# A change to a kernel

A Trainium2 kernel in raw Bass. Each change is traced through the code before it is run; then its result is given, and at the end why.

## The inputs

From the reference program:

~~~python
kernel_name = 'mk_recurrent_d1_jaxref_r4_0fa64e'
~~~

The reference program's inputs, by name, type and shape:

~~~text
L0_attn_x: float32 [8, 512, 256]
L0_attn_Wq: float32 [256, 256]
L0_attn_Wk: float32 [256, 256]
L0_attn_Wv: float32 [256, 256]
L0_attn_Wo: float32 [256, 256]
L0_attn_Wf: float32 [16, 256]
L0_attn_delta: float32 [16]
L0_attn_norm_weight: float32 [256]
L0_ffn_gate_w: float32 [8, 256]
L0_ffn_w_gate: float32 [8, 1024, 256]
L0_ffn_w_up: float32 [8, 1024, 256]
L0_ffn_w_down: float32 [8, 256, 1024]
~~~

## The kernel

This version passes the check below. Parts that the changes do not touch are left out, as marked.

~~~python
from contextlib import ExitStack
import numpy as np
import concourse.bass as bass
from concourse import mybir
ALU = mybir.AluOpType
ACT = mybir.ActivationFunctionType
AX = mybir.AxisListType
F32 = mybir.dt.float32
F32R = mybir.dt.float32r
I32 = mybir.dt.int32
U32 = mybir.dt.uint32
P = 128
B, N, D = 8, 512, 256
H, HD = 16, 16
E, I = 8, 1024
CAP = N // E * 2
TPB = N // P
NT = B * TPB
KD = D // P
NL = E + H
NLP = 32
HH = H // KD
G4 = 4
NG = H // G4
PAIR = 2 * HD
NPAIR = H // 2
MI = I // P
BW = 2 * KD * P + D
HALF = 2
HI, LO = 0, 1
PASSES = [(HI, HI), (HI, LO), (LO, HI)]
LN_EPS, RMS_EPS = 1e-5, 1e-6
TOPK_ROUND = 8
# ... lines 34 to 37 left out
def build(nc, x, w_attn, w_logit, delta, norm_w, w_experts, out):
# ... lines 39 to 45 left out
    with ExitStack() as whole:
        def sb_in(stack):
            return lambda name, shape, dt=F32: stack.enter_context(nc.sbuf_tensor(name, shape, dt))
        def ps_in(stack):
            return lambda name, shape: stack.enter_context(nc.psum_tensor(name, shape, F32))
        def sems_in(stack):
            def make(*names):
                made = [stack.enter_context(nc.semaphore(n)) for n in names]
                return made if len(made) > 1 else made[0]
            return make
        def pair_in(stack):
            make = sems_in(stack)
# ... lines 58 to 61 left out
        ident = sb("ident", [P, P])
# ... lines 63 to 75 left out
        xg, small, y_sb = sb("xg", [P, TPB, D]), sb("small", [P, TPB * D]), sb("y_sb", [P, TPB, D])
# ... lines 77 to 91 left out
        tri, ones, after = (consts[:, n * P:(n + 1) * P] for n in range(1, 4))
# ... lines 93 to 113 left out
def normalise(nc, stage, x_tiles, xn_tiles, w_attn, w_logit, delta, norm_w, ident, tri, ones, after, delta_row,
              logits, x_all, xn_stored, stat, w_in, attn_w, attn_raw, norm_col, arena, fixed):
    stack, sb, ps, sem, pair = stage
# ... lines 117 to 121 left out
    with stack:
# ... lines 123 to 140 left out
        with nc.Block() as block:
# ... lines 142 to 154 left out
            def _(pool):
# ... lines 156 to 177 left out
                def finish_root(p):
                    r = PARTS[p]
                    pool.wait_ge(root, p + 1)
                    for k in range(2):
                        at = 10 * p + 4 * k
# ... lines 183 to 209 left out
            def _(act):
# ... lines 211 to 228 left out
                def scaled(half):
                    act.wait_ge(nw, 10)
                    for t in range(2 * half, 2 * half + 2):
                        ins = act.activation(x_all[:, t, :], x_all[:, t, :], ACT.Identity,
                                             scale=rstd[:, t:t + 1], bias=shift[:, t:t + 1])
                    ins.then_inc(xn_done, 1)
# ... lines 235 to 317 left out
            def _(pe):
                pe.wait_ge(consts, 7)
                def turn(i):
# ... lines 321 to 327 left out
                    for k in range(KD):
                        for t in range(TPB):
                            tile = b % B * TPB + t
                            mm = pe.transpose(t_ps[s][:, k, t * P:(t + 1) * P], x_all[:, tile, k * P:(k + 1) * P], ident[:, :])
                    mm.then_inc(t_done[s], 1)
                def project(b):
# ... lines 334 to 338 left out
                    for k in range(KD):
                        for t in range(TPB):
                            mm = pe.matmul(l_ps[s][t * NLP:(t + 1) * NLP, 0:P], wc[:, k, :],
                                           raw_t[b % HELD][:, k, t * P:(t + 1) * P],
                                           start=(k == 0), stop=(k == KD - 1), skip_group_check=True)
                    mm.then_inc(l_done[s], 1)
                def turn_back(b):
                    pe.wait_ge(l_read[b % 2], b // 2 + 1)
                    pe.transpose(lt_ps[:, b * TPB:(b + 1) * TPB, :].rearrange("p t n -> p (t n)"), l_sb[b % 2][:, :],
                                 ident[:, :]).then_inc(l_turned, 1)
                pe.wait_ge(wl_in, 16)
                for k in range(KD):
                    mm = pe.matmul(l_ps[1][:, P:P + NLP], ones[:, :], wl[:, k, :], start=(k == 0), stop=(k == KD - 1))
                mm.then_inc(summed, 1)
# ... lines 353 to 359 left out
def top_step(dve, topk, n, aff_t, top_val, top_at):
    r, step = n // 3, n % 3
    at = slice(r * TOPK_ROUND, (r + 1) * TOPK_ROUND)
    if n:
        dve.wait_ge(topk, n)
    if step == 0:
        dve.max(top_val[:, at], aff_t[:, :]).then_inc(topk, 1)
    elif step == 1:
        dve.max_index(top_at[:, at], top_val[:, at], aff_t[:, :]).then_inc(topk, 1)
    else:
        dve.match_replace(aff_t[:, :], top_val[:, at], aff_t[:, :], -1.0).then_inc(topk, 1)
def mixed(nc, stage, x, out, xn_dram, qk_dram, lb_tiles, s_dram, ffn_dram, w_experts, d_out, ident, tri, ones,
          after, delta_row, logits, qs0, qs1, e_row, xg, small, y_sb, x_all, xn_stored, stat,
          attn_in, attn_raw, norm_col, dec_more, dec_last, ahead, aff_t, top_val, top_at, top_idx, top_rev, batch_base, neg_lb, exp_rest, exp_tot,
          attn_w, wo_r, w_r, hid_r, xgt, topk, arena, fixed):
    stack, sb, ps, sem, pair = stage
# ... lines 376 to 378 left out
    K_PART, Q_PART = (HI, HI, LO), (HI, LO, HI)
    LOADS = 3 + 3 * 2
    SB = TPB * NG
# ... lines 382 to 388 stand in the diff
    GATE, UP, DOWN = 0, KD * P, 2 * KD * P
    ROUNDS = CAP // TOPK_ROUND
    TOP_STEPS = 3 * ROUNDS - 1
    MASKED = -1e30
# ... lines 393 to 408 stand in the diff
        if u % SB not in PLACES[place]:
            return None
        kind, later, m = PLACES[place][u % SB]
        b = u // SB + later
        return (kind, b, m) if 0 <= b < B else None
    order = {job: n for n, job in enumerate(FIRST)}
    for u in range(LAST):
        for where in PLACES:
            if job_of(where, u):
                order[job_of(where, u)] = len(order)
# ... lines 419 to 426 left out
    with stack:
# ... lines 428 to 471 left out
        up_ps = [ps(f"up_ps{s}", [P, 512]) for s in range(2)]
# ... lines 473 to 494 left out
        def a_of(t):
            return a_more if t < FREE and t % 2 else a_ps[:, :, :]
        def free_at(job):
            n = order[job]
            if n < len(FIRST):
                return max(0, n - 2)
            return n if bank_of(job) is m_ps else 0
        m_done, m_read, merge = sem("m_done"), sem("m_read"), sem("merge")
        soft, aff_exp, aff_turned = sem("soft"), sem("aff_exp"), sem("aff_turned")
        chain, a_step, lb_summed, rest_summed = pair("chain"), pair("a_step"), sem("lb_summed"), sem("rest_summed")
        tot_set, lb_turned, t_hi = sem("tot_set"), sem("lb_turned"), sem("t_hi")
        xn_done, shift_done, v_hi, v_lo = [sem(f"xn_done{b}") for b in range(B)], sem("shift_done"), sem("v_hi"), sem("v_lo")
        wo_scaled, wo_hi, wo_lo = sem("wo_scaled"), sem("wo_hi"), sem("wo_lo")
        xt_in, row_in, masked = pair("xt_in"), sem("row_in"), sem("masked")
        lb_in = [sem(f"lb_in{n}") for n in range(4)]
        st_in, qk_out, qk_th, qk_hi, lo_done = pair("st_in"), pair("qk_out"), sem("qk_th"), sem("qk_hi"), sem("lo_done")
        e_done, a_done, a_read, av_done = sem("e_done"), sem("a_done"), sem("a_read"), sem("av_done")
        row_exp, qs_done, inter_done = sem("row_exp"), sem("qs_done"), sem("inter_done")
        s_step, o_sq, o_hi, o_lo = sem("s_step"), sem("o_sq"), sem("o_hi"), sem("o_lo")
        s_out, sq_added, sq_summed = pair("s_out"), sem("sq_added"), sem("sq_summed")
        zero_set, zeroed, base_set = sem("zero_set"), sem("zeroed"), sem("base_set")
        w_in, w_hi, w_lo = pair("w_in"), sem("w_hi"), sem("w_lo")
        gathered, x_hi, scattered, y_read = sem("gathered"), sem("x_hi"), sem("scattered"), sem("y_read")
        g_done, sg_done, t_done = sem("g_done"), sem("sg_done"), sem("t_done")
        up_done, h_done, hh_done, hl_done, dn_done = (sem("up_done"), sem("h_done"), sem("hh_done"),
                                                      sem("hl_done"), sem("dn_done"))
        r_step, x_in, s_in = sem("r_step"), sem("x_in"), sem("s_in")
        f_in, g2_done, c_step, o_done, o_out = sem("f_in"), sem("g2_done"), sem("c_step"), sem("o_done"), sem("o_out")
# ... lines 523 to 529 stand in the diff
            @block.sync
            def _(sp):
                def store_xn(b):
# ... lines 533 to 536 left out
                def load_x(b):
                    sp.wait_ge(xn_stored[b], 16)
                    sp.wait_ge(m_done, order["v", b - 2, 1] + 1)
                    for k in range(KD):
# ... lines 541 to 551 stand in the diff
                                         .broadcast_to([HH, HD, P])).then_inc(row_in, 16)
                def load_lb(n):
                    if n >= 4:
                        sp.wait_ge(e_done, 2 * n - (2 if n >= 6 else 6))
                    sp.dma_start(lb_of(n), lb_tiles[n // 2, n % 2 * HH:(n % 2 + 1) * HH, :].unsqueeze(0)
                                 .broadcast_to([P, HH, P])).then_inc(lb_here(n)[0], 16)
                def load_weights(n):
                    if n >= 2:
                        sp.wait_ge(w_lo, n - 1)
                    sp.dma_start(w_raw[n % 2][:, :], w_experts[n // MI, n % MI, :, :]).then_inc(w_in[n % 2], 16)
                def store_part(b, i):
                    n = 4 * b + i
                    sp.wait_ge(lo_done, n + 1)
                    if i == 0 and b >= 2:
                        sp.wait_ge(st_in[1], 16 * LOADS * 2 * (b - 1))
                    which, m = (K, i) if i < 2 else (Q, i - 2)
                    sp.dma_start(qk_dram[b % 2, which, :, m * P:(m + 1) * P, :].rearrange("l p n -> p l n"),
                                 f32(qk_r[n % 2][:, :, :])).then_inc(qk_out[n % 2], 16)
# ... lines 570 to 574 left out
                def load_stacks(ch):
# ... lines 576 to 584 left out
                    for g in range(3):
                        rows = qk_dram[b % 2, Q, Q_PART[g], :, cols].rearrange("(r p) n -> p r n", p=PAIR)
                        for h in range(2):
                            at = PAIR * g + HD * h
                            sp.dma_start(f32(q_st[s][at:at + HD, :, h, :]), rows[h * HD:(h + 1) * HD, :, :])\
                              .then_inc(st_in[s], 16)
                def store_s(ch):
                    sp.wait_ge(m_read, order["y", ch // TPB, ch % TPB] + 1)
# ... lines 593 to 608 left out
                def store_lb(p):
                    sp.wait_ge(lb_turned, 2 * p + 2)
                    sp.dma_start(lb_tiles.rearrange("(g t) h n -> (t h) g n", g=TPB)[:, GROUPS[p], :], lbt[p])\
                      .then_inc(d_out, 16)
                zero_rows = ffn_dram.rearrange("(p n) d -> p (n d)", p=P)
                for n in range(2):
                    load_weights(n)
                store_part(0, 0)
                store_lb(0)
                store_part(0, 1)
                sp.wait_ge(d_out, 16)
                sp.wait_ge(chain[0], CHAIN)
                for n in range(4):
                    load_lb(n)
                store_part(0, 2)
# ... lines 624 to 637 stand in the diff
                        store_xn(XN_STORES[u])
                    if u == AHEAD + 1:
                        sp.wait_ge(zero_set, 1)
                    if AHEAD + 1 <= u < AHEAD + 1 + B // 2:
# ... lines 642 to 652 stand in the diff
                        for n in range(B // 2):
                            fetch_s(n)
                    if 10 <= at <= 13 and b + 1 < B:
                        store_part(b + 1, at - 10)
                    if u % NG == 0 and u >= NG and u // NG + 1 < NT and (u // NG + 1) % TPB:
                        load_stacks(u // NG + 1)
                    if at == SB - 2 and b + 1 < B:
# ... lines 660 to 662 left out
                    if u == TS:
# ... lines 664 to 667 left out
                        sp.wait_ge(e_done, TS)
                        sp.wait_ge(m_done, order["x", E - 1, 3] + 1)
# ... lines 670 to 674 left out
                    if u == TS + 3:
                        fetch_s(B - 1)
                        sp.wait_ge(scattered, 16 * TPB * (2 * E - 1))
# ... lines 678 to 685 stand in the diff
                for n in range(F_EARLY, B):
                    sp.wait_ge(last_out[n - F_EARLY], 16)
                    fetch_f(n)
# ... lines 689 to 692 left out
            def _(pool):
# ... lines 694 to 697 left out
                def low(n):
                    pool.wait_ge(w_hi, n + 1)
                    pool.tensor_tensor(w_r[:, n % MI, LO, :], w_raw[n % 2][:, :], f32(w_r[:, n % MI, HI, :]),
                                       ALU.subtract).then_inc(w_lo, 1)
                def gather(e, half):
                    pool.wait_ge(topk, TOP_STEPS + 2)
                    if e == 0:
                        for b in range(half * TPB, (half + 1) * TPB):
                            pool.wait_ge(xn_stored[b], 16)
                    if half == 1:
                        pool.wait_ge(m_done, order["x", e, 1] + 1)
                    elif e >= 1:
                        pool.wait_ge(m_done, order["x", e - 1, 3] + 1)
                    for t in range(TPB):
                        b = half * TPB + t
                        pool.indirect_dma_start(
                            out=xg[:, t, :], out_offset=None, in_=xn_dram[0:(half + 1) * TPB * N, :],
                            in_offset=bass.IndirectOffsetOnAxis(ap=idx_all[:, e, b:b + 1], axis=0))\
                            .then_inc(gathered, 16)
                def scatter(n):
                    e, half = n // HALVES, n % HALVES
                    pool.wait_ge(y_read, 2 * n + 2)
                    if n == 0:
                        pool.wait_ge(zeroed, 16 * B)
                    for t in range(TPB):
                        b = half * TPB + t
                        pool.indirect_dma_start(
# ... lines 725 to 727 left out
                            .then_inc(last_out[t] if n == 2 * E - 1 else scattered, 16)
                def scaled(b):
                    for t in range(b * TPB, (b + 1) * TPB):
                        ins = pool.tensor_scalar(x_all[:, t, :], x_all[:, t, :], mv[:, t, 0:1], rstd[:, t:t + 1],
                                                 ALU.subtract, ALU.mult)
                    ins.then_inc(xn_done[b], 1)
# ... lines 734 to 736 left out
                def gates_sum(p):
                    pool.wait_ge(attn_in[2], 32)
                    shape = [P, PART[p].stop - PART[p].start, H]
                    pool.tensor_tensor(z[p], logits[:, PART[p], E:NL], delta_row[:, :].unsqueeze(1).broadcast_to(shape),
# ... lines 741 to 789 left out
                for n in range(FREE // 2):
                    mask(n)
                pool.wait_ge(wo_hi, 1)
                pool.tensor_tensor(wo_r[:, LO, :, :], attn_raw[:, 3, :, :], f32(wo_r[:, HI, :, :]),
                                   ALU.subtract).then_inc(wo_lo, 1)
                for u in range(LAST):
                    n = u - AHEAD
                    if u % 2 == 0 and FREE - 2 <= u < TS - 2:
# ... lines 798 to 804 left out
                    if n % MI == 1 and n > 1:
                        scatter(n // MI - 1)
                    if u % SB == SB - 1 and u // SB + 1 < E:
                        gather(u // SB + 1, 0)
                    if u % SB == (MI if u >= SB else 11) and u // SB < E:
# ... lines 810 to 816 stand in the diff
                    pool.wait_ge(last_out[t], 16)
            @block.scalar
            def _(act):
                def evacuate(job):
                    kind, b, m = job
                    n = order[job]
                    bank = bank_of(job)
                    if kind in ("k", "q"):
                        act.wait_ge(m_done, n + 1)
                        if 1 <= n < len(FIRST):
                            act.wait_ge(m_read, n)
                        act.activation(th[:, :], bank[:, :], ACT.Tanh, scale=0.5).then_inc(qk_th, 1)
                    elif kind == "v":
                        act.wait_ge(m_done, n + 1)
                        act.activation(v_pad[:, 2 * m:2 * m + 2, :, 0:3:2, :].rearrange("p c r s d -> p (c r) s d"),
                                       bank[:, :].rearrange("p (r s d) -> p r s d", s=2, d=HD), ACT.Copy)\
                           .then_inc(m_read, 1)
                    elif kind == "x":
                        half, kk = m // 2, m % 2
                        act.wait_ge(m_done, n + 1)
# ... lines 837 to 839 left out
                        if b >= 1:
                            act.wait_ge(up_done, (b - 1) * STEPS + (half + 1) * MI)
                        act.activation(xgt[:, HI, kk, half * 512:(half + 1) * 512], bank[:, :], ACT.Copy)\
                           .then_inc(x_hi, 1)
                    elif kind == "t":
                        at = slice(m * D, (m + 1) * D)
                        act.wait_ge(m_done, n + 1)
                        act.activation(xt[b % 2][:, HI, :, at], bank[:, :].rearrange("p (k n) -> p k n", k=KD), ACT.Copy)\
                           .then_inc(t_hi, 1)
                    elif kind == "y":
                        ch = b * TPB + m
                        act.wait_ge(m_done, n + 1)
                        if ch >= 2:
                            act.wait_ge(s_out[ch % 2], 16 * (ch // 2))
                        act.activation(s_sb[ch % 2], m_ps[:, 0:D], ACT.Copy).then_inc(m_read, 1)
                def split(job):
                    kind, b, m = job
                    if kind in ("k", "q"):
                        n = 4 * b + IQ[kind, m]
                        whole = k_f if kind == "k" else qs[b % 2]
                        act.wait_ge(m_read, order[job] + 1)
                        if n >= 2:
                            act.wait_ge(qk_out[n % 2], 16 * (n // 2))
                        act.activation(qk_r[n % 2][:, HI, :], whole[:, m, :], ACT.Copy).then_inc(qk_hi, 1)
                def decays(t):
# ... lines 865 to 868 left out
                    if t >= FREE:
                        act.wait_ge(av_done, (t - (FREE if t < FREE + DECS else DECS)) // NG + 1)
# ... lines 871 to 874 left out
                    ins.then_inc(e_done, 1)
# ... lines 876 to 882 left out
                def o_halves(ch):
                    act.wait_ge(av_done, ch + 1)
                    if ch >= 1:
                        act.wait_ge(m_done, order["y", (ch - 1) // TPB, (ch - 1) % TPB] + 1)
                    act.activation(sq, o_both, ACT.Square).then_inc(o_sq, 1)
                    act.activation(ot[:, HI, :, :], o_both, ACT.Copy).then_inc(o_hi, 1)
# ... lines 889 to 894 stand in the diff
                        for b in UNDER[n]:
                            act.wait_ge(xn_stored[b], 16)
                    if e >= 1:
                        act.wait_ge(dn_done, (e - 1) * STEPS + MI + m + 1)
                    act.activation(w_r[:, m, HI, :], w_raw[n % 2][:, :], ACT.Copy).then_inc(w_hi, 1)
# ... lines 900 to 922 left out
                def scaled(b):
                    if b >= 4:
                        act.wait_ge(shift_done, 2)
                    for t in range(b * TPB, (b + 1) * TPB):
                        ins = act.activation(x_all[:, t, :], x_all[:, t, :], ACT.Identity,
                                             scale=rstd[:, t:t + 1], bias=shift[:, t:t + 1])
                    ins.then_inc(xn_done[b], 1)
                def out_weights():
# ... lines 931 to 934 left out
                    act.activation(wo_r[:, HI, :, :], attn_raw[:, 3, :, :], ACT.Copy).then_inc(wo_hi, 1)
# ... lines 936 to 947 left out
                act.activation(attn_w[:, HI, 2, :, :], attn_raw[:, 2, :, :], ACT.Copy).then_inc(v_hi, 1)
# ... lines 949 to 965 left out
                for u in range(LAST):
                    n = u - AHEAD
                    first, second = job_of("gate", u), job_of("down", u)
# ... lines 969 to 975 left out
                    if u % NG == 0 and NG <= u <= TS:
                        o_halves(u // NG - 1)
                    if u < FREE - DECS:
# ... lines 979 to 987 stand in the diff
                    if 0 <= n < XS:
                        act.wait_ge(h_done, n + 1)
                        if n == 0:
                            act.wait_ge(av_done, 2)
                        if n >= 2:
                            act.wait_ge(dn_done, n - 1)
# ... lines 994 to 1000 stand in the diff
                        split(second)
                    if u == TS + 2:
# ... lines 1003 to 1006 left out
                for f in range(B):
# ... lines 1008 to 1011 left out
                    elif f >= 2:
# ... lines 1013 to 1015 left out
            def _(dve):
                def evacuate(job):
                    kind, b, m = job
                    n = order[job]
                    bank = bank_of(job)
                    if kind in ("k", "q"):
                        whole = k_f if kind == "k" else qs[b % 2]
                        dve.wait_ge(qk_th, 4 * b + IQ[kind, m] + 1)
                        dve.scalar_tensor_tensor(out=whole[:, m, :], in0=th[:, :], scalar=1.0, in1=bank[:, :],
# ... lines 1025 to 1030 stand in the diff
                            out=kds[m % 2].rearrange("p k (h d) -> p k h d", d=HD),
                            in0=m_ps[:, 0:D].rearrange("p (k h d) -> p k h d", k=KD, d=HD), scalar=0.5,
                            in1=spread(exp_rest[:, b * TPB + m, :].rearrange("p (k h) -> p k h", k=KD), HD),
                            op0=ALU.mult, op1=ALU.mult)\
                           .then_inc(m_read, 1)
                    elif kind == "u":
                        advance(b, m, n)
                    elif kind == "x":
                        half, kk = m // 2, m % 2
                        dst = slice(half * 512, (half + 1) * 512)
                        dve.wait_ge(x_hi, 4 * b + m + 1)
                        dve.tensor_tensor(xgt[:, LO, kk, dst], bank[:, :], f32(xgt[:, HI, kk, dst]), ALU.subtract)\
                           .then_inc(m_read, 1)
                    elif kind == "t":
                        at = slice(m * D, (m + 1) * D)
                        dve.wait_ge(t_hi, 2 * (b - 1) + m + 1)
                        dve.tensor_tensor(xt[b % 2][:, LO, :, at], bank[:, :].rearrange("p (k n) -> p k n", k=KD),
                                          f32(xt[b % 2][:, HI, :, at]), ALU.subtract).then_inc(m_read, 1)
                    elif kind == "top":
                        dve.wait_ge(m_done, n + 1)
                        dve.wait_ge(base_set, 1)
                        dve.wait_ge(chain[1], 1)
                        dve.tensor_copy(qs1[:, 0, 4 * B * E:8 * B * E], m_ps[:, 0:4 * B * E]).then_inc(m_read, 1)
                        dve.wait_ge(m_read, n + 1)
# ... lines 1055 to 1066 left out
                def advance(b, c, n):
                    pairs = block_mask[:, :, :, :].rearrange("p j s d -> p (j s d)").unsqueeze(1).broadcast_to([P, KD, P])
                    new = m_ps[:, 0:D].rearrange("p (k n) -> p k n", k=KD)
                    at = 3 * b + c
                    dve.wait_ge(m_done, n + 1)
                    dve.wait_ge(inter_done, at)
                    if c == 0:
                        dve.tensor_tensor(state, new, pairs, ALU.mult).then_inc(m_read, 1)
# ... lines 1075 to 1078 left out
                    dve.wait_ge(m_read, order["u", b, c - 1] + 1)
# ... lines 1080 to 1103 left out
                def gated(n):
                    e, half = n // HALVES, n % HALVES
# ... lines 1106 to 1115 left out
                def combine(f):
# ... lines 1117 to 1121 left out
                    for t in range(TPB):
                        at = slice(t * D, (t + 1) * D)
# ... lines 1124 to 1142 left out
                def scaled(b):
                    for t in range(b * TPB, (b + 1) * TPB):
                        ins = dve.tensor_scalar(x_all[:, t, :], x_all[:, t, :], mv[:, t, 0:1], rstd[:, t:t + 1],
                                                ALU.subtract, ALU.mult)
                    ins.then_inc(xn_done[b], 1)
# ... lines 1148 to 1153 left out
                dve.tensor_tensor(aff, router, spread(peak[:, :], E), ALU.subtract).then_inc(soft, 1)
# ... lines 1155 to 1179 left out
                for u in range(LAST):
# ... lines 1181 to 1188 left out
                    if 0 <= n < XS:
                        dve.wait_ge(up_done, n + 1)
                        dve.wait_ge(t_done, n + 1)
                        dve.tensor_tensor(up_ps[n % 2][:, :], sg[:, :], up_ps[n % 2][:, :], ALU.mult).then_inc(h_done, 1)
# ... lines 1193 to 1198 left out
                    if 0 <= n < XS:
                        dve.wait_ge(hh_done, n + 1)
                        dve.tensor_tensor(hid_r[n % 2][:, LO, :], up_ps[n % 2][:, :], f32(hid_r[n % 2][:, HI, :]),
                                          ALU.subtract).then_inc(hl_done, 1)
                    if u % NG == 0 and NG <= u <= TS:
                        dve.wait_ge(o_hi, u // NG)
# ... lines 1205 to 1211 stand in the diff
                    if second:
                        evacuate(second)
                        split(second)
# ... lines 1215 to 1219 left out
                gated(2 * E - 1)
# ... lines 1221 to 1223 left out
            def _(pe):
                def make(job):
                    kind, b, m = job
                    bank = bank_of(job)
                    if free_at(job):
                        pe.wait_ge(m_read, free_at(job))
                    if kind in ("k", "q"):
                        if kind == "k" and m == 0 and b >= 1:
                            pe.wait_ge(m_read, order["t", b, 1] + 1)
                        sec = 0 if kind == "q" else 1
                        for j, (wp, xp) in enumerate(PASSES):
                            for kk in range(KD):
                                mm = pe.matmul(bank[:, :], attn_w[:, wp, sec, kk, m * P:(m + 1) * P], xt[b % 2][:, xp, kk, :],
                                               start=(j == 0 and kk == 0),
                                               stop=(j == len(PASSES) - 1 and kk == KD - 1))
                    elif kind == "t":
                        if b >= 2:
                            pe.wait_ge(xt_in[b % 2], 16 * KD * (b // 2))
                        for kk in range(KD):
                            for t in range(2 * m, 2 * m + 2):
                                x = f32(xt[b % 2][:, LO, kk, t * P:(t + 1) * P]) if b >= 2 else \
                                    x_all[:, b * TPB + t, kk * P:(kk + 1) * P]
                                mm = pe.transpose(m_ps[:, (2 * kk + t % 2) * P:(2 * kk + t % 2 + 1) * P], x, ident[:, :])
                    elif kind == "v":
                        if b == 0:
                            pe.wait_ge(v_lo, 1)
                        for c in range(2):
                            at = slice((2 * m + c) * P, (2 * m + c + 1) * P)
                            for j, (xp, wp) in enumerate(PASSES):
                                for kk in range(KD):
                                    mm = pe.matmul(bank[:, c * D:(c + 1) * D], xt[b % 2][:, xp, kk, at], attn_w[:, wp, 2, kk, :],
                                                   start=(c == 0 and j == 0 and kk == 0),
                                                   stop=(j == len(PASSES) - 1 and kk == KD - 1), skip_group_check=True)
                    elif kind == "kt":
                        for kk in range(KD):
                            mm = pe.transpose(m_ps[:, kk * P:(kk + 1) * P], k_f[:, kk, m * P:(m + 1) * P], ident[:, :])
                    elif kind == "u":
                        for kk in range(KD):
                            for j in range(G4):
                                rows = slice(PAIR * j, PAIR * (j + 1))
                                mm = pe.matmul(m_ps[rows, kk * P:(kk + 1) * P], kds[m % 2][:, kk, rows],
                                               v_pad[:, m, kk * G4:(kk + 1) * G4, 0:3:2, :], start=(kk == 0),
                                               stop=True, skip_group_check=True)
                    elif kind == "x":
                        half, kk = m // 2, m % 2
# ... lines 1269 to 1274 stand in the diff
                    elif kind == "y":
                        pe.wait_ge(o_lo, b * TPB + m + 1)
                        if b == 0 and m == 0:
                            pe.wait_ge(wo_lo, 1)
                        for j, (xp, wp) in enumerate(PASSES):
                            for kk in range(KD):
                                mm = pe.matmul(m_ps[:, 0:D], ot[:, xp, kk, :], wo_r[:, wp, kk, :], start=(j == 0 and kk == 0),
                                               stop=(j == len(PASSES) - 1 and kk == KD - 1))
                    elif kind == "top":
                        pe.wait_ge(topk, TOP_STEPS + 1)
                        pe.transpose(m_ps[:, 0:P], top_rev[:, :], ident[:, :])
                        mm = pe.transpose(m_ps[:, P:2 * P], top_idx[:, :], ident[:, :])
                    mm.then_inc(m_done, 1)
                def scores(t):
# ... lines 1289 to 1293 left out
                    if t >= 2:
                        pe.wait_ge(a_read, t if t >= FREE else t - 1)
                    for j in range(G4 // 2):
                        r = g * G4 // 2 + j
                        mm = pe.matmul(a_of(t)[:, 2 * j:2 * j + 2, :], k_st[ch % 2][:, r, :], q_st[ch % 2][:, r, :, :],
                                       start=(j == 0), stop=True, skip_group_check=True)
                    mm.then_inc(a_done, 1)
                def squares(ch):
                    pe.wait_ge(sq_added, ch + 1)
                    for j in range(G4):
                        mm = pe.matmul(o_ps[PAIR * j:PAIR * (j + 1), D + ch:D + ch + 1], sq[:, 0, PAIR * j:PAIR * (j + 1)],
                                       one_col[:, :], start=True, stop=True, skip_group_check=True)
                    mm.then_inc(sq_summed, 1)
                def values(ch):
                    b, c = ch // TPB, ch % TPB
                    pe.wait_ge(m_read, order["v", b, c // 2] + 1)
# ... lines 1310 to 1312 left out
                    if c >= 1:
                        pe.wait_ge(m_read, order["u", b, c - 1] + 1)
                        pe.wait_ge(qs_done, b + 1)
                        for k in range(KD):
                            for j in range(G4):
                                mm = pe.matmul(o_ps[PAIR * j:PAIR * (j + 1), k * P:(k + 1) * P],
# ... lines 1319 to 1321 left out
                        mm.then_inc(inter_done, 1)
                    pe.wait_ge(a_read, NG * (ch + 1))
                    for kk in range(KD):
                        for late in range(2):
                            for j in range(G4):
                                h = (kk * G4 + j) * 2 + late
                                pads = v_pad[:, c, kk * G4 + j, :, :].rearrange("p a d -> p (a d)")
                                mm = pe.matmul(o_ps[PAIR * j:PAIR * (j + 1), kk * P:(kk + 1) * P],
                                               pads[:, late * HD:late * HD + PAIR],
                                               dec_of(NG * ch + h // G4)[:, h % G4, :],
                                               start=(c == 0 and kk == 0 and late == 0), stop=(late == 1),
                                               skip_group_check=True)
# ... lines 1334 to 1350 stand in the diff
                    gate_up(n, GATE, g_ps).then_inc(g_done, 1)
                def up(n):
                    if n >= 2:
                        pe.wait_ge(hl_done, n - 1)
                    gate_up(n, UP, up_ps[n % 2]).then_inc(up_done, 1)
                def down(n):
                    p, m = n % 2, n % MI
                    pe.wait_ge(hl_done, n + 1)
                    if n == 0:
                        pe.wait_ge(lb_turned, 4)
                        pe.wait_ge(a_read, FREE)
                    for j in range(TPB):
                        if m == 0 and j % 2 == 0 and n >= MI:
                            pe.wait_ge(y_read, 2 * (n // MI - 1) + j // 2 + 1)
                        for q, (a, b) in enumerate(PASSES):
                            mm = pe.matmul(y_ps[:, j, :], hid_r[p][:, a, j * P:(j + 1) * P], w_r[:, m, b, DOWN:DOWN + D],
                                           start=(m == 0 and q == 0 and j % 2 == 0),
                                           stop=(m == MI - 1 and q == len(PASSES) - 1), skip_group_check=True)
                    mm.then_inc(dn_done, 1)
                def sums(p):
# ... lines 1371 to 1380 left out
                    for g in range(GROUPS[p].start, GROUPS[p].stop):
                        mm = pe.transpose(lbt_ps[:, g, :], lb[:, g * 8:(g + 1) * 8, :].rearrange("p t h -> p (t h)"),
                                          ident[:, :])
                    mm.then_inc(lb_turned, 1)
                make(FIRST[0])
                pe.wait_ge(soft, 5)
                for c in range(2):
                    mm = pe.transpose(aff_ps[:, c * P:(c + 1) * P], kd[:, c * P:(c + 1) * P], ident[:, :])
                mm.then_inc(aff_turned, 1)
                for job in FIRST[1:4]:
                    make(job)
# ... lines 1392 to 1397 stand in the diff
                    first, second = job_of("gate", u), job_of("down", u)
                    if 0 <= n < XS:
                        gate(n)
                    if first:
                        make(first)
# ... lines 1403 to 1406 left out
                    if job_of("values", u):
                        make(job_of("values", u))
# ... lines 1409 to 1413 left out
                    if 1 <= n <= XS:
                        down(n - 1)
                    if second:
                        make(second)
# ... lines 1418 to 1449 left out
~~~

## The check

Each version is built for the chip and then run in the instruction-level simulator with its race detector on. The run must end, and the outputs must be finite and agree with the reference within bounds. A version can fail by a data race, a semaphore race, a deadlock, NaN or inf, wrong values, a read of memory that it has not written, or a refusal by the build. The simulator fills memory that was never written with NaN and refuses most reads of bytes that still belong to an earlier tile.

## Change 1, to the kernel above

~~~diff
--- before.py
+++ after.py
@@ -382,7 +382,7 @@
     HALVES = B // TPB
     STEPS = HALVES * MI
     AHEAD = 8
-    XN_STORES = {3: 4, 5: 5, 8: 6, 10: 7}
+    XN_STORES = {3: 4, 7: 5, 8: 6, 10: 7}
     UNDER = {2: (0,), 3: (0, 1), 4: (2, 3), 5: (3, 4), 6: (5, 6), 7: (6, 7)}
     TS, XS = B * SB, E * STEPS
     LAST = AHEAD + XS + 1
@@ -393,16 +393,16 @@
     DECS = 5
     FREE = 8
     F_EARLY = TPB
-    BESIDE_JOB = (3, 2, 2, 9, 0)
-    FIRST = [("k", 0, 0), ("k", 0, 1), ("q", 0, 0), ("q", 0, 1), ("v", 0, 0), ("v", 0, 1)]
+    BESIDE_JOB = (3, 2, 2, 4, 0, 5)
+    FIRST = [("k", 0, 0), ("k", 0, 1), ("q", 0, 0), ("q", 0, 1), ("v", 0, 0), ("v", 0, 1), ("kt", 0, 0)]
     AFTER_GATE = {0: ("kt", 0, 0), 1: ("v", 0, 1), 2: ("kt", 0, 1), 3: ("x", 0, 0), 4: ("t", 1, 0), 6: ("x", 0, 1), 7: ("kt", 0, 2),
                   8: ("t", 1, 1), 9: ("k", 1, 0), 10: ("k", 1, 1), 11: ("q", 1, 0), 12: ("q", 1, 1), 13: ("v", 1, 0),
                   14: ("x", 0, 2), 15: ("x", 0, 3)}
     AFTER_VALUES = {4: ("u", 0, 0), 8: ("u", 0, 1), 12: ("u", 0, 2)}
     AFTER_DOWN = {1: ("y", -1, 3), 5: ("y", 0, 0), 9: ("y", 0, 1), 14: ("y", 0, 2)}
     PLACES = {"gate": AFTER_GATE, "values": AFTER_VALUES, "down": AFTER_DOWN}
-    SPECIAL = {("gate", 1): None, ("gate", 3): None, ("down", 0): ("top", 0, 0), ("gate", 6): None,
-               ("down", 6): ("x", 0, 0), ("gate", 7): ("x", 0, 1), ("down", 7): ("kt", 0, 2)}
+    SPECIAL = {("gate", 0): ("top", 0, 0), ("gate", 1): None, ("gate", 3): None, ("down", 4): ("x", 0, 0),
+               ("gate", 5): ("x", 0, 1), ("gate", 6): None}
     def job_of(place, u):
         if (place, u) in SPECIAL:
             return SPECIAL[place, u]
@@ -523,7 +523,7 @@
         f_in = [sem(f"f_in{b}") for b in range(B)]
         last_out = [sem(f"last_out{t}") for t in range(TPB)]
         def block_of(u):
-            m = u % SB - 2 if u >= SB else u - 5
+            m = u % SB - 2 if u >= SB else u - 2 if u < 4 else u - 5 if u >= 7 else -1
             n = u // SB * MI + m
             return n if 0 <= m < MI and n < E * MI else None
         with nc.Block() as block:
@@ -541,11 +541,11 @@
                         sp.dma_start(f32(xt[b % 2][:, LO, k, :]).rearrange("p (t n) -> p t n", n=P),
                                      xn_dram[b * N:(b + 1) * N, k * P:(k + 1) * P].rearrange("(t p) n -> p t n", p=P))\
                           .then_inc(xt_in[b % 2], 16)
-                def load_rows(b, halves=range(KD)):
+                def load_rows(b):
                     if b >= 1:
                         sp.wait_ge(qs_done, b)
                         sp.wait_ge(tot_set, b)
-                    for kk in halves:
+                    for kk in range(KD):
                         for c in range(TPB):
                             sp.dma_start(e_row[:, kk, c * P:(c + 1) * P],
                                          lb_tiles[b * TPB + c, kk * HH:(kk + 1) * HH, :].unsqueeze(1)
@@ -624,14 +624,15 @@
                 store_xn(2)
                 for n in range(2):
                     sp.wait_ge(qk_out[n], 16)
+                store_part(0, 3)
                 load_keys(0)
-                store_part(0, 3)
-                load_rows(0, [0])
                 store_xn(3)
                 load_stacks(0)
+                store_lb(1)
                 load_stacks(1)
-                load_rows(0, [1])
-                store_lb(1)
+                for n in range(4, 6):
+                    load_lb(n)
+                load_rows(0)
                 for u in range(LAST):
                     b, at = u // SB, u % SB
                     if u in XN_STORES:
@@ -642,11 +643,13 @@
                         for n in range(2 * (u - AHEAD - 1), 2 * (u - AHEAD - 1) + 2):
                             sp.dma_start(zero_rows[:, n * TPB * D:(n + 1) * TPB * D],
                                          y_sb[:, :, :].rearrange("p t d -> p (t d)")).then_inc(zeroed, 16)
-                    if u >= 1 and block_of(u - 1) is not None and block_of(u - 1) + 2 < E * MI:
+                    if u >= 1 and block_of(u - 1) is not None and u > 3 and block_of(u - 1) + 2 < E * MI:
                         load_weights(block_of(u - 1) + 2)
+                    if u in (6, 7):
+                        load_weights(u - 4)
                     if at == 2 and b >= 1 and b + 1 < B:
                         load_x(b + 1)
-                    if at == 6 and b + 1 < B:
+                    if at == (9 if b == 0 else 6) and b + 1 < B:
                         load_rows(b + 1)
                     if u == TS - SB + 2:
                         sp.wait_ge(m_done, order["v", B - 1, 1] + 1)
@@ -678,8 +681,6 @@
                     if TS + 3 <= u < TS + 3 + F_EARLY:
                         sp.wait_ge(dn_done, XS - MI + (u - TS - 3) + 1)
                         fetch_f(u - TS - 3)
-                    if u in (0, 2):
-                        load_lb(u // 2 + 4)
                     if u >= FREE and u % 2 == 0 and (u + 4) // 2 < 2 * NT:
                         load_lb((u + 4) // 2)
                 sp.wait_ge(dn_done, XS)
@@ -810,7 +811,7 @@
                         gather(u // SB, 1)
                     if block_of(u) is not None:
                         low(block_of(u))
-                    if u == 5:
+                    if u == 6:
                         scaled(6)
                 scatter(2 * E - 1)
                 for t in range(TPB):
@@ -889,6 +890,8 @@
                 def weights(n):
                     e, m = n // MI, n % MI
                     act.wait_ge(w_in[n % 2], 16 * (n // 2 + 1))
+                    if n < 2:
+                        act.wait_ge(e_done, FREE)
                     if n == 1:
                         act.wait_ge(d_out, 32)
                     if n in UNDER:
@@ -979,9 +982,9 @@
                         decays(u + DECS)
                     if FREE - 1 <= u < TS - 1:
                         decays(u + 1)
-                    if u in (2, 4):
-                        scaled(3 + u // 2)
-                    if u == 3:
+                    if u == 5:
+                        scaled(5)
+                    if u == 7:
                         rows(0)
                     if first:
                         split(first)
@@ -994,7 +997,9 @@
                         act.activation(hid_r[n % 2][:, HI, :], up_ps[n % 2][:, :], ACT.Copy).then_inc(hh_done, 1)
                     if block_of(u) is not None:
                         weights(block_of(u))
-                    if u % SB == 10 and u // SB + 1 < B:
+                    if u == 2:
+                        scaled(4)
+                    if u % SB == (11 if u < SB else 10) and u // SB + 1 < B:
                         rows(u // SB + 1)
                     if second:
                         evacuate(second)
@@ -1025,6 +1030,8 @@
                                                  op0=ALU.add, op1=ALU.mult).then_inc(m_read, 1)
                     elif kind == "kt":
                         dve.wait_ge(m_done, n + 1)
+                        if n < len(FIRST):
+                            dve.wait_ge(m_read, n)
                         if b % 2 == 0 and b <= 2 and m == 0:
                             dve.wait_ge(a_step[b // 2], A_STEPS)
                         dve.scalar_tensor_tensor(
@@ -1205,7 +1212,7 @@
                         dve.tensor_tensor(ot[:, LO, :, :], o_both, f32(ot[:, HI, :, :]), ALU.subtract).then_inc(o_lo, 1)
                     if u == 9:
                         scaled(7)
-                    if u == 5:
+                    if u == 7:
                         split(FIRST[3])
                     if MI <= n < XS and n % MI == 0:
                         gated(n // MI - 1)
@@ -1269,6 +1276,14 @@
                         if b == 0 and m == 0:
                             pe.wait_ge(soft, 6)
                             pe.wait_ge(a_step[1], 5)
+                        if b == 0 and half == 0:
+                            for t in range(TPB if m == 0 else 0):
+                                pe.wait_ge(gathered, 16 * (t + 1))
+                                for k in range(KD):
+                                    mm = pe.transpose(up_ps[k][:, t * P:(t + 1) * P], xg[:, t, k * P:(k + 1) * P], ident[:, :])
+                                    if t == TPB - 1:
+                                        mm.then_inc(m_done, 1)
+                            return
                         pe.wait_ge(gathered, 16 * TPB * (2 * b + half + 1))
                         for t in range(TPB):
                             mm = pe.transpose(bank[:, t * P:(t + 1) * P], xg[:, t, kk * P:(kk + 1) * P], ident[:, :])
@@ -1334,17 +1349,22 @@
                     mm.then_inc(av_done, 1)
                 def gate_up(n, sec, bank):
                     half, m = n // MI % HALVES, n % MI
-                    for j, (a, b) in enumerate(PASSES):
+                    passes = ((HI, HI), (LO, HI), (HI, LO)) if n == 0 else PASSES
+                    for j, (a, b) in enumerate(passes):
+                        if n == 0 and sec == GATE and b == LO:
+                            pe.wait_ge(m_read, order["x", 0, 1] + 1)
                         for k in range(KD):
                             at = sec + k * P
                             mm = pe.matmul(bank[:, :], w_r[:, m, a, at:at + P], xgt[:, b, k, half * 512:(half + 1) * 512],
-                                           start=(j == 0 and k == 0), stop=(j == len(PASSES) - 1 and k == KD - 1))
+                                           start=(j == 0 and k == 0), stop=(j == len(passes) - 1 and k == KD - 1))
                     return mm
                 def gate(n):
                     e, half, m = n // STEPS, n // MI % HALVES, n % MI
                     if half == 0:
                         pe.wait_ge(w_lo, e * MI + m + 1)
-                    if m == 0:
+                    if n == 0:
+                        pe.wait_ge(x_hi, 2)
+                    elif m == 0:
                         pe.wait_ge(m_read, order["x", e, 2 * half + 1] + 1)
                     if n >= 1:
                         pe.wait_ge(t_done, n)
@@ -1392,6 +1412,7 @@
                 sums(0)
                 make(FIRST[4])
                 make(FIRST[5])
+                make(FIRST[6])
                 sums(1)
                 for u in range(LAST):
                     n = u - AHEAD
~~~

### Trace

1. Hunks in order.
- `XN_STORES`: store of batch 5 moves from u=5 to u=7.
- `BESIDE_JOB` becomes (3,2,2,4,0,5); `FIRST` gains ("kt",0,0); `SPECIAL` moves `top`, `x00`, `x01`. This touches `order`, `m_done`, `m_read`, `m_ps`.
- `block_of`: blocks 0 and 1 go to u=2 and u=3. This touches `w_raw`, `w_r`, `w_in`, `w_hi`, `w_lo`.
- `load_rows` loses `halves`. On SP, `store_part(0,3)`, `store_lb(1)`, `load_lb(4..5)`, `load_rows(0)` are reordered, and weight loads 2 and 3 get a condition of their own, `u in (6, 7)`.
- Pool: `scaled(6)` moves to u=6. ACT: new wait `e_done, FREE`; `scaled(4)`, `scaled(5)`, `rows` move.
- DVE: `kt` in FIRST waits on `m_read`; `split(FIRST[3])` moves to u=7.
- PE: the first `x` pair goes into `up_ps[0]`, `up_ps[1]` with a wait on `gathered` for each t; `gate_up` reorders the passes of block 0; `gate(0)` waits on `x_hi`; `make(FIRST[6])` is added.

2. Job numbers. FIRST takes 0 to 6. Then u=0 gate `top` is 7, u=2 gate `kt01` is 8, u=4 gate `t10` is 9, u=4 values `u00` is 10, u=4 down `x00` is 11, u=5 gate `x01` is 12, u=5 down `y00` is 13, u=7 gate `kt02` is 14. Is any job issued twice? `("gate",0)` overrides the `kt00` entry, `("gate",1)` removes `v01`, and gates 3 and 6 remove the ordinary `x` entries. No duplicate arises.

3. `kt00` as job 6. `free_at` gives max(0, 6-2)=4, so PE waits for `m_read` 4. It reads `k_f`, written by jobs 0 and 1, which are counted by then. `bank_of` is left out, so which earlier FIRST job held `m_ps` cannot be checked; a rotation over three banks fits the formula n-2. The DVE side adds `dve.wait_ge(m_read, n)` with n=6, so its increment cannot overtake the ACT increments of `v00` and `v01`. That ordering closes.

4. `BESIDE_JOB`. The old sum is 16 and the new sum is 3+2+2+4+0+5=16. The consumer is left out. The evacuation of `kt00` waits `a_step[0]` for `A_STEPS`; whether those steps precede it is also in left out lines.

5. Weights. `block_of(2)=0`, `block_of(3)=1`, u=4..6 gives None, u=7 gives 2, u=12 gives 7, u=13 gives None, u=18 gives 8. Each of 0..7 appears once. SP preloads 0 and 1, then loads 2 at u=6 and 3 at u=7. At u=8 it loads `block_of(7)+2`=4. The wait `w_lo, n-1` for n=2 needs low(0), which Pool issues at u=2. At n=3 it needs `w_lo` 2, from u=3. No cycle is visible here.

6. Does ACT block itself at `act.wait_ge(e_done, FREE)`? Before the loop it has `DECS`=5 decays, and u=0,1,2 add decays 5,6,7, which come before `weights(0)` in the iteration. `e_done` reaches 8. `weights(1)` at u=3 needs `d_out` 32, from `store_lb(1)`, which SP issues before its loop once `lb_turned` is 4. PE issues `sums(1)` before its loop. This closes as far as printed.

7. `load_lb(4)` waits `e_done` 2 and `load_lb(5)` waits 4. Both are below the five decays that precede ACT's loop, so SP is not held by the loop. `load_lb(6)` comes at u=8. The calls removed at u=0 and u=2 are replaced one for one.

8. The `x` pair. `make(("x",0,0))` has m=0, half=0 and runs t=0..3. At t=3 both k=0 and k=1 do `mm.then_inc(m_done, 1)`, lifting `m_done` from 11 to 12 and 13. `make(("x",0,1))` runs no transposes and returns. ACT waits m_done 12 and 13 for `x00` and `x01`, so the counts agree. The two outputs lie in different banks, so ACT may read `up_ps[0]` while PE finishes `up_ps[1]`. `up(0)` at u=8 follows gate(0), which waits m_read 13, so those banks have been read.

9. `gate(0)` waits `x_hi` 2. Passes (HI,HI) and (LO,HI) read only `xgt[:, HI, 0..1, 0:512]`, written by the two ACT copies. The third pass waits `order["x",0,1]+1`=13 on `m_read`, when DVE has written LO. Start and stop flags sit on j=0 and j=2. Legal and ordered.

10. What feeds those transposes? Pool's `gather(0, 0)` runs
`for t in range(TPB): ... pool.indirect_dma_start(out=xg[:, t, :], ...).then_inc(gathered, 16)`
with no wait between the four DMAs. All four can be in flight, all on the single semaphore `gathered`. PE now does
`pe.wait_ge(gathered, 16 * (t + 1))`
so it waits for 16, 32, 48, 64 and reads `xg[:, t, ...]` after each.

11. Does `gathered >= 16` show that the t=0 gather has landed? The Trainium skill's page on DMA bandwidth and descriptors says that a DMA's increment is made of separate +1 writes from the SDMA engines, which finish independently. It says that two DMAs in flight on one semaphore let the later one's early completions fill the earlier one's count, and asks for one semaphore per in-flight slot. Example: 15 from gather 0 plus 1 from gather 1 makes 16 while one share of `xg[:, 0, :]` is still missing. The values 32 and 48 suffer in the same way; only 64 is a full total.

12. Might the shared Pool queue order them? The same page states that DMAs through one queue are not ordered in completion and that nothing orders them across engines. So queue order does not rescue the wait.

13. Does another wait cover it? Before the partial wait stand only `soft` 6 and `a_step[1]` 5, neither of which is raised by a gather. The replaced path waited `16 * TPB * (2*b + half + 1)` = 64, the total of everything issued. The next gather, half 1, waits `m_done` for `x01`, so it cannot mix with the first group; that keeps 64 sound but does nothing for 16, 32 and 48. The kernel elsewhere gives `last_out[t]` one semaphore per t where it waits on each part singly, and splits `w_in` and `qk_out` by parity.

14. Remaining: `rows(0)` at u=7 and `split(FIRST[3])` at u=7 both precede `values(1)`, which waits `qs_done`. `scaled(4)` at u=2, `scaled(5)` at u=5, `scaled(6)` at u=6 precede their stores at u=3, 7, 8. The transpose of `top` at gate 0 waits on `topk`; where DVE issues the last steps is left out.

15. Weighing. The fault on `gathered` is in printed lines and holds on every schedule as an ambiguous wait: increments of four unordered DMAs can meet the thresholds 16, 32 and 48. It should be reported as a semaphore race; the data hazard on `xg` is its consequence. The left out lines around `bank_of` and the DVE steps are lesser uncertainties.

Verdict before the run: it fails with a semaphore race (chance of passing: 8 in 100).

### Result

The version failed with a semaphore race.

~~~text
SemaphoreRace: PE (I-6999) waits for semaphore $214 gathered >= 16, which can be met by Pool (I-1526) (incremented it to 16) and also by Pool (I-1535) (incremented it to 64): on hardware the wait may pass after either.
~~~

## Trying a fix

Steps 10 and 11 found it: `gathered >= 16` is PE's wait at t=0, and Pool's unordered gathers carry semaphore $214 from 16 to 64. Each of the four first gathers needs its own semaphore, which keeps the waits per tile; later totals on `gathered` then lose 64.

~~~diff
--- before.py
+++ after.py
@@ -516,4 +516,5 @@
         w_in, w_hi, w_lo = pair("w_in"), sem("w_hi"), sem("w_lo")
         gathered, x_hi, scattered, y_read = sem("gathered"), sem("x_hi"), sem("scattered"), sem("y_read")
+        first_gathered = [sem(f"first_gathered{t}") for t in range(TPB)]
         g_done, sg_done, t_done = sem("g_done"), sem("sg_done"), sem("t_done")
         up_done, h_done, hh_done, hl_done, dn_done = (sem("up_done"), sem("h_done"), sem("hh_done"),
@@ -715,5 +716,5 @@
                             out=xg[:, t, :], out_offset=None, in_=xn_dram[0:(half + 1) * TPB * N, :],
                             in_offset=bass.IndirectOffsetOnAxis(ap=idx_all[:, e, b:b + 1], axis=0))\
-                            .then_inc(gathered, 16)
+                            .then_inc(first_gathered[t] if e == 0 and half == 0 else gathered, 16)
                 def scatter(n):
                     e, half = n // HALVES, n % HALVES
@@ -1279,5 +1280,5 @@
                         if b == 0 and half == 0:
                             for t in range(TPB if m == 0 else 0):
-                                pe.wait_ge(gathered, 16 * (t + 1))
+                                pe.wait_ge(first_gathered[t], 16)
                                 for k in range(KD):
                                     mm = pe.transpose(up_ps[k][:, t * P:(t + 1) * P], xg[:, t, k * P:(k + 1) * P], ident[:, :])
@@ -1285,5 +1286,5 @@
                                         mm.then_inc(m_done, 1)
                             return
-                        pe.wait_ge(gathered, 16 * TPB * (2 * b + half + 1))
+                        pe.wait_ge(gathered, 16 * TPB * (2 * b + half))
                         for t in range(TPB):
                             mm = pe.transpose(bank[:, t * P:(t + 1) * P], xg[:, t, kk * P:(kk + 1) * P], ident[:, :])
~~~

Each `first_gathered[t]` receives 16 from one DMA only, so its wait has one meaning. The wait of `("x", 0, 2)` becomes 64, exactly what `gather(0, 1)` adds, and later groups follow in steps of 64. Four more semaphores must fit the 256 on the core, of which some are reserved, and a left-out wait on `gathered` would be 64 too high. The stopped run may also have hidden a fault in the moved jobs. Passing remains likelier than not. Chance of passing: 77 in 100.

The patched version failed with a data race.

~~~text
RaceCondition: Single-core race (core 0)
WRITE(w_raw1) without proper synchronization with prior op WRITE(w_raw1) that updates w_in1 to 32, but this WRITE only waited on w_in1 >= 16. Both are SDMA packets (numbered per (queue, engine) ring, over the whole run, in the order their producers registered them): prior is packets on HWDGE queue of SP (qSPDynamicHW) engines 0,1,2,3,4,5,6,7,8,9,10,11,12,13,14,15 (#55 on engine 0); current is packets on HWDGE queue of SP (qSPDynamicHW) engines 0,1,2,3,4,5,6,7,8,9,10,11,12,13,14,15 (#67 on engine 0): same ring (engine 0), but no packet from #55 up to (not including) #67 carries DMB or WB, and a [cut]
[cut]
~~~

### A second try, on top of the first

The `gathered` race is gone, and a fault that it hid now shows. The end of the message is cut. Its `w_in1` and `w_raw1` are the semaphore and buffer of odd blocks. Block 3 is loaded twice: step 5 overlooked u=4, where `block_of(3)` is 1 and `u > 3` holds, so `load_weights(3)` runs, raising `w_in[1]` to 32. The new `if u in (6, 7)` issues it again at u=7. Both wait only for `w_lo` 2, which reaches back to block 1's load, `w_in[1]` 16, so nothing orders #67 after #55; every later odd block would also count 16 too many. One load must go. Raising the guard to `u > 4` keeps the placement at u=6 and u=7 and issues block 2 before block 3.

~~~diff
--- before.py
+++ after.py
@@ -645,5 +645,5 @@
                             sp.dma_start(zero_rows[:, n * TPB * D:(n + 1) * TPB * D],
                                          y_sb[:, :, :].rearrange("p t d -> p (t d)")).then_inc(zeroed, 16)
-                    if u >= 1 and block_of(u - 1) is not None and u > 3 and block_of(u - 1) + 2 < E * MI:
+                    if u > 4 and block_of(u - 1) is not None and block_of(u - 1) + 2 < E * MI:
                         load_weights(block_of(u - 1) + 2)
                     if u in (6, 7):
~~~

With the guard, u=5 to 7 find `block_of(u - 1)` None, so blocks 2 and 3 load only at u=6 and u=7, and u=8 takes block 4. `load_weights(5)` then waits for `w_lo` 4, behind ACT's wait for `w_in[1]` 32. ACT takes block 2 at u=7 and block 3 at u=8, so no cycle appears. The remaining risk is another hidden fault in moved jobs over left-out buffers; a pass is likelier. Chance of passing: 77 in 100.

The patched version passed the check.

The pass confirms four counts of one gather each, totals on `gathered` lowered by 64, and one load of block 3. It does not prove each moved job alone, and the version was not run on a chip. The patch cures both faults and keeps the wait per tile and the loads at u=6 and u=7; only the duplicate at u=4 goes. The printed lines show no other place to mend.

## Why change 1 failed

A threshold identifies one DMA only if no other DMA in flight can supply its count. The Trainium skill's DMA page gives the mechanism: SDMA engines post separate +1 writes, so each in-flight slot needs its own semaphore. The replaced wait asked for the total of all four gathers, which has one meaning. By the skill page a chip could transpose rows that have not landed (not run).

The second fault has its own rule: an SP DMA may write again a buffer that an SP DMA wrote last only after a wait that reaches back to the landing of that last write. A repeated load keeps the same `w_lo, n - 1` threshold, so it waits for the release before the first copy and not for that copy. Before the change the guard alone issued these loads: `block_of` gave blocks 0 and 1 at u=5 and u=6, so blocks 2 and 3 were loaded once each, at u=6 and u=7.

The trace in hindsight. Steps 10 to 13 decided the first fault, and the first run's message bears them out. Step 5 is false: "then loads 2 at u=6 and 3 at u=7" omits the load at u=4, which the second run reported as a data race. The first copy alone brings `w_in[1]` to the 32 that ACT awaits for block 3, so that wait could pass while the second copy overwrites `w_raw[1]`; the extra 16 would then meet the 48 awaited for block 5 before its load. The patched version lacks this fault. Steps 3, 4 and 14 leaned on left-out lines openly; steps 6 and 7 (the five early decays), step 8 (ACT reading `up_ps[0]`) and step 14 in its claim about the place of `values(1)` did so without naming them. The pass, with those parts unchanged, shows no failure there in the simulator.

To carry over. When one wait for a batch of unordered DMAs is split into a wait per DMA, check that each has its own semaphore, or is issued only after the one before it has landed. When a load schedule is moved by conditions on the loop index, list every trip that issues each load, to catch a block loaded twice.
